# A change to a kernel

A Trainium2 kernel in raw Bass. Each change is traced through the code before it is run; then its result is given, and at the end why.

## The inputs

From the reference program:

~~~python
kernel_name = 'mk_vit_tower_cls_d4_tok_img512_r4_323f3f'
~~~

The reference program's inputs, by name, type and shape:

~~~text
x: float32 [8, 1, 128, 128]
cls_tok: float32 [1, 1, 128]
L0_tok_W1_w: float32 [128, 256]
L0_tok_W1_b: float32 [128]
L0_tok_W1_sw: float32 [128, 256]
L0_tok_W1_sb: float32 [128]
L0_tok_W2_w: float32 [128, 256]
L0_tok_W2_b: float32 [128]
L0_tok_W2_sw: float32 [128, 256]
L0_tok_W2_sb: float32 [128]
L0_tok_W3_w: float32 [128, 128]
L0_tok_W3_b: float32 [128]
L0_tok_eps_in1: float32 [256]
L0_tok_eps_out1: float32 [128]
L0_tok_eps_in2: float32 [256]
L0_tok_eps_out2: float32 [128]
L0_attn_delta_w: float32 [128, 128]
L0_attn_qkv_w: float32 [128, 128]
L0_attn_g1: float32 [16]
L0_attn_g2: float32 [16]
L0_attn_g3: float32 [16]
L0_ffn_g1: float32 [128, 8]
L0_ffn_g2: float32 [8, 128, 8]
L0_ffn_W1: float32 [8, 8, 128, 256]
L0_ffn_b1: float32 [8, 8, 256]
L0_ffn_W2: float32 [8, 8, 256, 128]
L0_ffn_b2: float32 [8, 8, 128]
L1_attn_q_w: float32 [128, 128]
L1_attn_q_b: float32 [128]
L1_attn_q_g: float32 [128]
L1_attn_q_be: float32 [128]
L1_attn_q_m: float32 [128]
L1_attn_q_v: float32 [128]
L1_attn_k_w: float32 [128, 128]
L1_attn_k_b: float32 [128]
L1_attn_k_g: float32 [128]
L1_attn_k_be: float32 [128]
L1_attn_k_m: float32 [128]
L1_attn_k_v: float32 [128]
L1_attn_v_w: float32 [128, 128]
L1_attn_v_b: float32 [128]
L1_attn_v_g: float32 [128]
L1_attn_v_be: float32 [128]
L1_attn_v_m: float32 [128]
L1_attn_v_v: float32 [128]
L1_attn_p_w: float32 [128, 128]
L1_attn_p_b: float32 [128]
L1_attn_p_g: float32 [128]
L1_attn_p_be: float32 [128]
L1_attn_p_m: float32 [128]
L1_attn_p_v: float32 [128]
L1_attn_f1_w: float32 [512, 128]
L1_attn_f1_b: float32 [512]
L1_attn_f1_g: float32 [512]
L1_attn_f1_be: float32 [512]
L1_attn_f1_m: float32 [512]
L1_attn_f1_v: float32 [512]
L1_attn_f2_w: float32 [128, 512]
L1_attn_f2_b: float32 [128]
L1_attn_f2_g: float32 [128]
L1_attn_f2_be: float32 [128]
L1_attn_f2_m: float32 [128]
L1_attn_f2_v: float32 [128]
L1_ffn_W1: float32 [8, 128, 256]
L1_ffn_b1: float32 [8, 256]
L1_ffn_W2: float32 [8, 256, 128]
L1_ffn_b2: float32 [8, 128]
L1_ffn_Wg: float32 [128, 8]
L1_ffn_bg: float32 [8]
L2_attn_W_qkv: float32 [384, 128]
L2_attn_b_qkv: float32 [384]
L2_attn_W_out: float32 [128, 128]
L2_attn_b_out: float32 [128]
L2_ffn_ln_g: float32 [128]
L2_ffn_ln_b: float32 [128]
L2_ffn_w_r: float32 [8, 128]
L2_ffn_b_r: float32 [8]
L2_ffn_W1: float32 [8, 128, 512]
L2_ffn_b1: float32 [8, 512]
L2_ffn_W2: float32 [8, 512, 128]
L2_ffn_b2: float32 [8, 128]
L3_attn_W_qkv: float32 [128, 384]
L3_attn_b_qkv: float32 [384]
L3_attn_W_out: float32 [128, 128]
L3_attn_b_out: float32 [128]
L3_attn_decay_logits: float32 [8]
L3_attn_ln_g: float32 [128]
L3_attn_ln_b: float32 [128]
L3_ffn_gate_w: float32 [16, 128]
L3_ffn_expert_bias: float32 [16]
L3_ffn_shared_gate_up: float32 [256, 128]
L3_ffn_shared_down: float32 [128, 128]
L3_ffn_expert_gate_up: float32 [16, 256, 128]
L3_ffn_expert_down: float32 [16, 128, 128]
~~~

## The kernel

This version passes the check below. Parts that the changes do not touch are left out, as marked.

~~~python
from contextlib import ExitStack
import concourse.bass as bass
import numpy as np
from concourse import mybir
F32 = mybir.dt.float32
F32R = mybir.dt.float32r
BF16 = mybir.dt.bfloat16
ALU = mybir.AluOpType
ACT = mybir.ActivationFunctionType
AX = mybir.AxisListType.X
D = 128
B = 8
# ... lines 13 to 16 left out
N = B * T
HALF = N // 2
HB = B // 2
H = 8
HD = D // H
VW = HD + 1
TT = 104
NT = N // TT
# ... lines 25 to 27 left out
CONST_BLOCKS = [
    ("ident", D), ("mean", D), ("centre", D), ("blk_mean", D), ("blk_one", D), ("blk_kv", D), ("headmask", H),
    ("rev", 16), ("index", T), ("causal", T), ("pos", NPATCH), ("perm", 7 * D), ("eps", 2),
]
CONST_AT = {}
# ... lines 33 to 41 left out
COL = {name: i for i, name in enumerate(COLS)}
# ... lines 43 to 46 left out
MAT = {name: i for i, name in enumerate(MATS)}
MATS_FIRST = MAT["a1q"]
ROUTE_W = [72, 8, 8, 16]
ROUTE_AT = [0, 72, 80, 88]
ROUTES = sum(ROUTE_W)
class Moe:
    def __init__(self, layer, experts, hidden, unroll, gated):
        self.layer, self.E, self.U, self.gated = layer, experts, unroll, gated
        self.cols = 3 * hidden if gated else 2 * hidden + hidden // D
        self.I = experts // unroll
        self.n0 = self.k0 = self.i0 = 0
# ... lines 58 to 64 stand in the diff
MOES = [Moe(0, 64, 256, 4, False), Moe(1, 8, 256, 4, False), Moe(2, 8, 512, 4, False), Moe(3, 16, 128, 4, True)]
for _m, _next in zip(MOES, MOES[1:]):
    _next.n0, _next.k0, _next.i0 = _m.n0 + _m.E, _m.k0 + _m.E * _m.S, _m.i0 + _m.I
def tower(nc, patches, consts, cols_d, mats_d, route_d, rows_eo, bias_rows,
          w_moe, b2_moe, gate_rows, out):
    ctx = ExitStack()
    with ctx:
        def sb(name, shape, dt=F32):
            return ctx.enter_context(nc.sbuf_tensor(name, shape, dt))
        def sem(name):
            return ctx.enter_context(nc.semaphore(name))
        cst = sb("cst", [D, CONST_W])
        def const(name, k=None, w=None):
            at, width = CONST_AT[name]
            if k is not None:
                at, width = at + k * w, w
            return cst[:, at:at + width]
# ... lines 82 to 86 left out
        bias_bc = sb("bias_bc", [D, 32])
        h = sb("h", [D, N])
        xn = sb("xn", [D, N])
        hx = sb("hx", [D, N])
        lnv = sb("lnv", [D, N])
        sq = sb("sq", [D, N])
        rstd = sb("rstd", [D, N])
        t = [sb(f"t{i}", [D, N]) for i in range(10)]
        qm = sb("qm", [D, H, N])
# ... lines 96 to 121 left out
        gates = sb("gates", [TT, NT, 64])
        gT = sb("gT", [64, N])
        cb = sb("cb", [D, 4, N])
        ab = sb("ab", [D, 4, HALF])
        tb = sb("tb", [D, 2, HALF])
        gb = sb("gb", [D, 4, HALF])
        vs = sb("vs", [D, 2, N])
        def eb_of(b):
            return eb[:, b % 2] if b % 4 < 2 else vs[0:T, b % 2, :].rearrange("p (h n) -> p h n", h=H)
        aff = sb("aff", [TT, NT * 16])
        rings = [sb(f"w{m.layer}_sb", [D, m.U, m.cols]) for m in (MOES[0], MOES[2])]
        w_sb = [rings[0], rings[0], rings[1], rings[1]]
        xr = sb("xr", [D, 2, N], F32R)
        wr = sb("wr", [D, 2, 2, max(m.F for m in MOES)], F32R)
        ws_sb = sb("ws_sb", [D, 384])
        b2_sb = [sb(f"b2_{m.layer}", [m.E, D]) for m in MOES[:3]]
        wr_flat = wr[:, :, :, :].rearrange("p a b n -> p (a b n)")
        perm_r = wr_flat[:, 0:7 * D]
        vr = wr_flat[:, 7 * D:7 * D + 2 * N].rearrange("p (a n) -> p a n", a=2)
        PAIR = 2 * HD
# ... lines 142 to 145 left out
        ps = ctx.enter_context(nc.psum_tensor("ps", [D, 8, BANK], F32))
        def pair(k, rows=D):
            return ps[0:rows, 2 * k:2 * k + 2, 0:HALF]
        def two(ap):
            return ap.rearrange("p (a n) -> p a n", a=2)
# ... lines 151 to 154 left out
        noise wn_ready emb_g emb_gate emb_n emb_ng emb_clamped emb_e emb_x emb_proj h_ready
        ln_centred ln_squared ln_var ln_log ln_rstd ln_out ln_post x_split pool_ready gates_stored
        a0_w a0_n a0_qa a0_max a0_inv a0_wsum a0_sq a0_ms a0_log a0_rinv a0_q a0_vF a0_vT a0_vtok a0_scores a0_ea_in a0_eb_in a0_ea a0_eb a0_eT a0_eat a0_v2
        a0_y a0_ytok a0_yT a0_yF a0_out
        bn_std bn_ready a1_qkv a1_v a1_tr a1_ktok a1_vtok a1_kv a1_kvm a1_o a1_orelu a1_p a1_prelu a1_x1
        a1_f1 a1_h1 a1_f2 a1_y
        a2_qkv a2_in a2_prod a2_io a2_rin a2_rin_i a2_rin_o a2_ri a2_rI a2_ksplit a2_vsplit a2_perm a2_prod2 a2_hats a2_sig a2_einp a2_e a2_ks a2_qk a2_A a2_vw a2_vs a2_vse a2_t a2_acc a2_r a2_out
# ... lines 162 to 179 stand in the diff
                return
            eng.wait_ge(s, value)
        block = ctx.enter_context(nc.Block())
        def mat(name):
            return mats[:, MAT[name], :]
        def c_(name):
            return col[:, COL[name]:COL[name] + 1]
        @block.sync
        def _(sp):
            sp.dma_start(col[:, :], cols_d).then_inc(S["ld_noise"], 16)
            sp.dma_start(eo_rows[:, :, :], rows_eo.rearrange("(o a) n -> o a n", o=1).broadcast_to([D, 2, D])).then_inc(S["ld_noise"], 16)
# ... lines 191 to 196 left out
            sp.dma_start(bias_bc[:, :], bias_rows.rearrange("(o n) -> o n", o=1).broadcast_to([D, 32])).then_inc(S["ld_bias"], 16)
            sp.dma_start(mats[:, MATS_FIRST:, :], mats_d[:, MATS_FIRST:, :]).then_inc(S["ld_mat1"], 16)
            for m in MOES:
                L = m.layer
                def load(i, u):
                    e = i * m.U + u + (1 if m.gated else 0)
                    if L > 0 and isinstance(i, int) and i == 0:
                        prev = MOES[L - 1]
                        sp.wait_ge(X["g_used"], prev.k0 + (prev.E - prev.U + u + 1) * prev.S)
                    if not (isinstance(i, int) and i == 0):
                        sp.wait_ge(X["g_used"], ((i - 1) * m.U + u + 1) * m.S + m.k0)
                    src = w_moe[L][e] if isinstance(e, int) else w_moe[L][bass.ds(e, 1)].rearrange("o p n -> p (o n)")
                    sp.dma_start(w_sb[L][:, u, 0:m.cols], src).then_inc(w_loaded[u], 16)
                def load_gates(i, u):
                    sp.dma_start(cb[:, u, :], gate_rows[bass.ds(i * m.U + u + m.n0, 1), :].broadcast_to([D, N])
                                 ).then_inc(gates_loaded[u], 16)
                if m.gated:
                    sp.dma_start(ws_sb[:, :], w_moe[L][0]).then_inc(S["ld_shared"], 16)
                for u in range(m.U):
                    load(0, u)
                sp.wait_ge(rt["rows"], L + 1)
                sp.dma_start(gate_rows[m.n0:m.n0 + m.E, :], gT[0:m.E, :]).then_inc(S["gates_stored"], 16)
                sp.wait_ge(S["gates_stored"], 16 * (L + 1))
# ... lines 220 to 230 left out
            sp.wait_ge(S["h_ready"], 20)
# ... lines 232 to 234 left out
        def _(pe):
            def mm(o, lhsT, rhs, start=True, stop=True, **kw):
                return nc.tensor.matmul(o, lhsT, rhs, start=start, stop=stop, **kw)
            def full(k, lhsT, src, start=True, stop=True):
                for a in range(2):
                    last = mm(ps[:, 2 * k + a, 0:HALF], lhsT, src[:, a * HALF:(a + 1) * HALF], start, stop)
                return last
            def halves(k, lhsT, src, ready):
                for a in range(2):
                    mm(ps[:, 2 * k + a, 0:HALF], lhsT, src[:, a * HALF:(a + 1) * HALF]).then_inc(ready, 1)
            def ln(k, src, ready, value):
                for a in range(2):
                    pe.wait_ge(ready, value - 1 + a)
                    mm(ps[:, a, 0:HALF], const("centre"), src[:, a * HALF:(a + 1) * HALF]).then_inc(S["ln_centred"], 1)
                for a in range(2):
                    pe.wait_ge(S["ln_squared"], 2 * k + a + 1)
                    mm(ps[:, 2 + a, 0:HALF], const("mean"), sq[:, a * HALF:(a + 1) * HALF]).then_inc(S["ln_var"], 1)
# ... lines 252 to 258 left out
            for a in range(2):
                pe.wait_ge(S["emb_x"], a + 1)
                mm(ps[:, 4 + a, 0:HP], mat("w3"), t[4][:, a * HP:(a + 1) * HP]).then_inc(S["emb_proj"], 1)
# ... lines 262 to 266 left out
            for a in range(2):
                pe.wait_ge(S["a0_sq"], a + 1)
                mm(ps[:, 2 + a, 0:HALF], const("blk_mean"), sq[:, a * HALF:(a + 1) * HALF]).then_inc(S["a0_ms"], 1)
# ... lines 270 to 276 left out
            def scores_ij(b):
                wait(pe, S["a0_ea_in"], b)
# ... lines 279 to 287 left out
            def turn(b):
                pe.wait_ge(S["a0_ea"], b + 1)
                wait(pe, S["a0_eat"], b)
                for hh in range(H):
                    last = nc.tensor.transpose(ps[0:T, 4 + hh // 4, (hh % 4) * T:(hh % 4 + 1) * T],
                                               ea[:, b % 2, hh, :], const("ident")[0:T, 0:T])
                last.then_inc(S["a0_eT"], 1)
            def weigh(b):
                pe.wait_ge(S["a0_eat"], b + 1)
                wait(pe, S["a0_ytok"], b - 1)
                for hh in range(H):
                    mm(ps[0:T, 6 + b % 2, hh * VW:(hh + 1) * VW], eat[:, b % 2, hh, :], vtok[:, b, hh, :])
                pe.wait_ge(S["a0_v2"], b + 1)
                for hh in range(H):
                    last = mm(ps[0:T, 6 + b % 2, H * VW + hh * HD:H * VW + (hh + 1) * HD],
# ... lines 303 to 305 left out
            for b in range(-2, B):
# ... lines 307 to 313 left out
                if b + 2 < B:
                    wait(pe, S["a0_eb_in"], b + 2)
# ... lines 316 to 318 left out
            def to_features(done, ready):
                for b in range(B):
                    pe.wait_ge(done, b + 1)
                    last = nc.tensor.transpose(ps[:, b // HB, (b % HB) * T:(b % HB + 1) * T], ytok[:, b, :],
                                               const("ident")[0:T, 0:T])
                last.then_inc(ready, 1)
            to_features(S["a0_ytok"], S["a0_yT"])
            pe.wait_ge(S["a0_yF"], 1)
            halves(1, mat("a0q"), t[3], S["a0_out"])
            def route(m, src, res_src):
                w, at = ROUTE_W[m.layer], ROUTE_AT[m.layer]
                for k in range(NT):
# ... lines 331 to 369 stand in the diff
                    at = 2 * D if m.gated else (m.C + c) * D
                    pe.wait_ge(X["g_ready"], k + 1)
                    mm(ps[:, 6 + a, 0:HALF], W[:, u, at:at + D], gb[:, m.slot(u, s), :], False, final and m.gated).then_inc(X["g_used"], 1)
                AHEAD = 2
                def body(i, final):
# ... lines 375 to 389 stand in the diff
                        body(i, False)
                body(m.I - 1, True)
                if not m.gated:
                    if L == 0:
                        pe.wait_ge(S["ld_bias"], 5 * 16)
                    for a in range(2):
                        mm(ps[:, 6 + a, 0:HALF], b2_sb[L][:, :], gT[0:m.E, a * HALF:(a + 1) * HALF],
                           False, True).then_inc(moe_done, 1)
            def open_sum(m, src, res_src):
                full(3, const("ident"), res_src, True, False)
                if m.gated:
                    pe.wait_ge(S["ld_shared"], 16)
                    for a in range(2):
                        for j in range(2):
                            last = mm(ps[:, 2 + 2 * a + j, 0:HALF], ws_sb[:, j * D:(j + 1) * D], src[:, a * HALF:(a + 1) * HALF])
                        last.then_inc(rt["shared_h"], 1)
            ln(1, h, S["h_ready"], 4)
            pe.wait_ge(S["ln_out"], 4)
            pe.wait_ge(S["ld_bias"], 5 * 16)
            route(MOES[0], xn, h)
            experts(MOES[0], xn)
            ln(2, h, S["h_ready"], 6)
            pe.wait_ge(S["ln_out"], 6)
            pe.wait_ge(S["ld_mat1"], 16)
            def half_mm(bank, lhsT, src, a, start=True, stop=True):
                return mm(ps[:, bank, 0:HALF], lhsT, src[:, a * HALF:(a + 1) * HALF], start, stop)
            for a in range(2):
                for k, name in enumerate(("a1q", "a1k", "a1v")):
                    half_mm(2 * k + a, mat(name), xn, a).then_inc(S["a1_qkv"], 1)
            for a in range(2):
                for k in range(2):
                    pe.wait_ge(S["a1_v"], 3 * a + 2 + k)
                    for c in range(HB):
                        last = nc.tensor.transpose(ps[0:T, 2 * k + a, c * D:(c + 1) * D],
                                                   t[1 + k][:, (a * HB + c) * T:(a * HB + c + 1) * T], const("ident"))
# ... lines 425 to 473 left out
            for j in range(2):
                for a in range(2):
                    pe.wait_ge(S["a2_prod2"], 2 * j + a + 1)
                    half_mm(4 + 2 * j + a, const("blk_one"), t[3 + j], a).then_inc(S["a2_hats"], 1)
# ... lines 478 to 483 left out
            full(1, const("blk_one"), t[3]).then_inc(S["a2_A"], 1)
            pe.wait_ge(S["a2_ksplit"], 2)
            pe.wait_ge(S["a2_perm"], 1)
            shifted(0, 1, xr).then_inc(S["a2_ks"], 1)
            pe.wait_ge(S["a2_sig"], 2)
            shifted(2, 2, xr).then_inc(S["a2_ks"], 1)
            for dlt in range(1, H):
                pe.wait_ge(S["a2_vsplit"], 2)
                wait(pe, S["a2_vse"], dlt - 1)
# ... lines 493 to 495 left out
                full(1, const("blk_one"), t[3 + dlt % 2]).then_inc(S["a2_A"], 1)
                if dlt + 2 < H:
                    shifted(2 * ((dlt + 1) % 2), dlt + 2, xr).then_inc(S["a2_ks"], 1)
# ... lines 499 to 503 left out
            pe.wait_ge(S["h_ready"], 14)
# ... lines 505 to 508 left out
            for k, name in ((1, "a3k"), (0, "a3q"), (2, "a3v")):
                full(k, mat(name), xn).then_inc(S["a3_qkv"], 1)
# ... lines 511 to 516 left out
            def scores3(b):
# ... lines 518 to 520 left out
                wait(pe, S["a3_att"], b - 1)
# ... lines 522 to 527 left out
            for b in range(B):
                if b + 1 < B:
                    scores3(b + 1)
                if b < 2:
                    pe.wait_ge(S["a3_qkc"], 1)
                    wait(pe, S["a3_den_out"], b)
                    mm(ps[:, 7, 0:HALF], const("blk_one"), t[4][:, b * HALF:(b + 1) * HALF]).then_inc(S["a3_den"], 1)
# ... lines 535 to 539 left out
                for hh in range(H):
                    rows = slice(hh // 2 * PAIR, hh // 2 * PAIR + PAIR)
# ... lines 542 to 544 left out
            for a in range(2):
                pe.wait_ge(S["a3_yF"], a + 1)
                mm(ps[:, 4 + a, 0:HALF], mat("a3o"), t[3][:, a * HALF:(a + 1) * HALF]).then_inc(S["a3_out"], 1)
# ... lines 548 to 553 left out
        def _(act):
            def fn(o, i, f, **kw):
                return nc.scalar.activation(o, i, f, **kw)
# ... lines 557 to 560 left out
            def ln(k):
# ... lines 562 to 564 left out
                for a in range(2):
                    act.wait_ge(S["ln_var"], 2 * k + a + 1)
                    fn(half(lnv, a), ps[:, 2 + a, 0:HALF], ACT.Ln, bias=eps_ln).then_inc(S["ln_log"], 1)
# ... lines 568 to 580 left out
            fn(bnst[:, 0, :], col[:, COL["bn_v_q"]:COL["bn_v_q"] + NBN], ACT.Sqrt, bias=eps_ln).then_inc(S["bn_std"], 1)
            nc.scalar.preload_act_table_set("natural_log_exp_and_others")
            for a in range(2):
                act.wait_ge(S["emb_clamped"], a + 1)
                fn(t[2][:, a * HP:(a + 1) * HP], t[0][:, a * HP:(a + 1) * HP], ACT.Exp).then_inc(S["emb_e"], 1)
                fn(t[1][:, a * HP:(a + 1) * HP], ps[:, a, 0:HP], ACT.Identity, bias=small[:, 0:1]).then_inc(S["emb_gate"], 1)
# ... lines 587 to 593 left out
            for a in range(2):
                act.wait_ge(S["a0_ms"], a + 1)
                fn(half(lnv, a), ps[:, 2 + a, 0:HALF], ACT.Ln, bias=eps_rms).then_inc(S["a0_log"], 1)
# ... lines 597 to 600 left out
            fn(decay[:, 0, :], const("index"), ACT.Exp, scale=small[:, 6:7])
            fn(decay[:, 1, :], const("index"), ACT.Exp, scale=small[:, 7:8]).then_inc(S["a3_dec"], 1)
# ... lines 603 to 608 left out
            for b in range(-1, B):
                if 0 <= b:
                    act.wait_ge(S["a0_eT"], b + 1)
                    wait(act, S["a0_y"], b - 1)
                    fn(eat[:, b % 2].rearrange("p (a h) n -> p a (h n)", a=2), pair(2, T), ACT.Copy).then_inc(S["a0_eat"], 1)
                if b + 1 < B:
                    act.wait_ge(S["a0_ea_in"], b + 2)
                    fn(ea[:, (b + 1) % 2], ea[:, (b + 1) % 2], ACT.Exp).then_inc(S["a0_ea"], 1)
                    act.wait_ge(S["a0_eb_in"], b + 2)
                    fn(eb_of(b + 1), eb_of(b + 1), ACT.Exp).then_inc(S["a0_eb"], 1)
            act.wait_ge(S["a0_yT"], 1)
# ... lines 620 to 670 stand in the diff
            ln(2)
            act.wait_ge(S["bn_ready"], 1)
            for a in range(2):
                for k in range(3):
                    act.wait_ge(S["a1_qkv"], 3 * a + k + 1)
                    bn(half(t[k], a), ps[:, 2 * k + a, 0:HALF], k).then_inc(S["a1_v"], 1)
            for a in range(2):
                act.wait_ge(S["a1_tr"], 2 * a + 2)
                fn(vtok1[:, a * HB:(a + 1) * HB, :].rearrange("p b n -> p (b n)"), ps[0:T, 2 + a, :], ACT.Copy).then_inc(S["a1_vtok"], 1)
            for a in range(2):
                act.wait_ge(S["a1_o"], a + 1)
                fn(half(t[3], a), ps[:, 6 + a, 0:HALF], ACT.Relu).then_inc(S["a1_orelu"], 1)
            for a in range(2):
                act.wait_ge(S["a1_p"], a + 1)
                bn(half(t[4], a), ps[:, a, 0:HALF], 3).then_inc(S["a1_prelu"], 1)
            for c in range(NFF1):
                for a in range(2):
                    act.wait_ge(S["a1_f1"], 2 * c + a + 1)
                    bn(half(h1[:, c, :], a), ps[:, 2 + 2 * (c % 2) + a, 0:HALF], 5 + c).then_inc(S["a1_h1"], 1)
            for a in range(2):
# ... lines 691 to 697 stand in the diff
            for a in range(2):
                for k, name in enumerate(("l2bq", "l2bk", "l2bv")):
                    act.wait_ge(S["a2_qkv"], 3 * a + k + 1)
                    fn(half(t[k], a), ps[:, 2 * k + a, 0:HALF], ACT.Identity if k == 2 else ACT.Sigmoid, bias=c_(name)).then_inc(S["a2_in"], 1)
            for a in range(2):
                act.wait_ge(S["a2_rin"], a + 1)
                fn(rin_full[0][:, a * HB:(a + 1) * HB, :].rearrange("p b (h d) -> p (b h) d", h=H),
                   rin[:, 0, a * HB:(a + 1) * HB, :].rearrange("p b h -> p (b h)").unsqueeze(2).broadcast_to([T, HB * H, HD]),
                   ACT.Copy).then_inc(S["a2_rin_i"], 1)
            for a in range(2):
                act.wait_ge(S["a2_ri"], 3 + a)
                fn(half(t[5], a), ps[:, a, 0:HALF], ACT.Copy).then_inc(S["a2_rI"], 1)
            for a in range(2):
                act.wait_ge(S["a2_hats"], a + 1)
                fn(half(t[9], a), ps[:, 4 + a, 0:HALF], ACT.Sigmoid).then_inc(S["a2_sig"], 1)
            nc.scalar.preload_act_table_set("natural_log_exp_and_others")
            for a in range(2):
                act.wait_ge(S["a2_einp"], a + 1)
                fn(half(t[6], a), half(t[6], a), ACT.Exp).then_inc(S["a2_e"], 1)
            for d in range(1, H):
                act.wait_ge(S["a2_vs"], d)
                wait(act, S["a2_t"], d - 1)
# ... lines 720 to 726 stand in the diff
            for k, name in ((1, "l3bk"), (0, "l3bq")):
                act.wait_ge(S["a3_max"], 2 - k)
                fn(two(t[k][:, :]), pair(k), ACT.Exp, bias=c_(name)).then_inc(S["a3_exp"], 1)
            act.wait_ge(S["a3_qkv"], 3)
            fn(two(t[2][:, :]), pair(2), ACT.Identity, bias=c_("l3bv")).then_inc(S["a3_v"], 1)
            act.wait_ge(S["a3_kT"], 1)
            fn(ktok[:, :, :].rearrange("p (a b) n -> p a (b n)", a=2), ps[0:T, 6:8, :], ACT.Copy).then_inc(S["a3_ktok"], 1)
            for a in range(2):
                act.wait_ge(S["a3_q"], a + 2)
                for hh in range(H // 2, H):
                    last = fn(half(qm[:, hh, :], a), half(t[0], a), ACT.Identity, scale=const("headmask")[:, hh:hh + 1])
                last.then_inc(S["a3_qa"], 1)
                if a == 0:
                    act.wait_ge(S["a3_vT"], 1)
                    act.wait_ge(S["a3_zero"], 1)
                    for c in range(2):
                        for odd in range(2):
                            last = fn(vmask[c].rearrange("p b (g o) n -> p (b g) o n", o=2)[:, :, odd, odd * HD:(odd + 1) * HD],
                                      ps[0:T, c, :].rearrange("p (g o d) -> p g o d", o=2, d=HD)[:, :, odd, :], ACT.Copy)
                    last.then_inc(S["a3_vm"], 1)
            for a in range(2):
                act.wait_ge(S["a3_out"], a + 1)
                fn(half(t[4], a), ps[:, 4 + a, 0:HALF], ACT.Identity, bias=c_("l3bo")).then_inc(S["a3_z"], 1)
# ... lines 750 to 756 stand in the diff
            V = nc.vector
            chain = [0]
            def link(ins):
                chain[0] += 1
                ins.then_inc(S["dve_chain"], 1)
                dve.wait_ge(S["dve_chain"], chain[0])
# ... lines 763 to 766 left out
            def bc(ap, *shape):
                return ap.broadcast_to(list(shape))
            def half(ap, a):
                return ap[:, a * HALF:(a + 1) * HALF]
            def per_img(cols_):
                return bc(cols_.unsqueeze(2), D, B, T)
            def pair4(k, rows=D):
                return ps[0:rows, 2 * k:2 * k + 2, 0:HALF].rearrange("p a (b t) -> p a b t", b=HB)
# ... lines 775 to 784 left out
            for l in range(2):
                row = nz[:, 0, 6 + l * D:6 + (l + 1) * D]
                tmp = t[8][:, 0:2 * D].rearrange("p (c n) -> p c n", c=2)
                link(V.tensor_tensor(tmp, mats[:, 4 + 2 * l:6 + 2 * l, :], bc(row.unsqueeze(1), D, 2, D), ALU.mult))
# ... lines 789 to 812 left out
            for a in range(2):
                dve.wait_ge(S["emb_proj"], a + 1)
                V.scalar_tensor_tensor(half(h, a).rearrange("p (b t) -> p b t", b=HB)[:, :, 1:T],
                                       ps[:, 4 + a, 0:HP].rearrange("p (b t) -> p b t", b=HB), c_("b3"),
                                       bc(const("pos").unsqueeze(1), D, HB, NPATCH), ALU.add, ALU.add).then_inc(S["h_ready"], 1)
# ... lines 818 to 856 left out
            def shift(b, pk, j, dst, done, between):
# ... lines 858 to 861 left out
                V.tensor_tensor(dst.rearrange("p (a h) n -> p a h n", a=2), pair4(pk, T),
                                bc(stat.unsqueeze(3), T, 2, HB, T), ALU.subtract).then_inc(done, 1)
# ... lines 864 to 868 left out
            def y_rows(b, eps, extra, ready, done):
                dve.wait_ge(ready, b + 1)
                rows = ps[0:T, 6 + b % 2, 0:H * VW].rearrange("p (h d) -> p h d", h=H)
# ... lines 872 to 877 left out
                link(V.reciprocal(r.unsqueeze(2), den))
                last = V.tensor_tensor(yb, rows[:, :, 0:HD], bc(r.unsqueeze(2), T, H, HD), ALU.mult)
# ... lines 880 to 883 left out
            for b in range(-2, B + 1):
                if b + 2 < B:
                    dve.wait_ge(S["a0_scores"], 2 * (b + 2) + 1)
                    wait(dve, S["a0_eT"], b + 1)
# ... lines 888 to 890 left out
                if b + 2 < B:
                    dve.wait_ge(S["a0_scores"], 2 * (b + 2) + 2)
                    wait(dve, S["a0_y"], b - 1)
# ... lines 894 to 896 left out
            for a in range(2):
                dve.wait_ge(S["a0_out"], a + 1)
                V.tensor_tensor(half(h, a), half(h, a), ps[:, 2 + a, 0:HALF], ALU.add).then_inc(S["h_ready"], 1)
            def split_high(m, i, u):
                n = i * m.U + u
                w, hi = w_sb[m.layer][:, u, 0:m.F], wr[:, u % 2, 0, 0:m.F]
                dve.wait_ge(w_loaded[u], (i + 1 + m.i0) * 16)
                if not (isinstance(n, int) and n < 2):
                    dve.wait_ge(X["h_ready"], (n - 1) * m.S + m.k0)
                V.tensor_copy(hi, w).then_inc(X["w_split_hi"], 1)
            def split_low(m, i, u):
                n = i * m.U + u
                w, hi, lo = w_sb[m.layer][:, u, 0:m.F], wr[:, u % 2, 0, 0:m.F], wr[:, u % 2, 1, 0:m.F]
                dve.wait_ge(X["w_split_hi"], n + 1 + m.n0)
                V.tensor_tensor(lo, w, hi.bitcast(F32), ALU.subtract).then_inc(X["w_split"], 1)
            def route(m):
                R, E = rt, min(m.E, 8) if m.layer == 0 else m.E
                rows = NT * (9 if m.layer == 0 else 1)
# ... lines 915 to 933 stand in the diff
                    return bc(stat.unsqueeze(2), TT, rows, E)
                top = {0: 2, 1: 1, 2: 2, 3: 3}[m.layer]
                rev = bc(revb[:, 0:E].unsqueeze(1), TT, rows, E)
                softmax = m.layer in (0, 2)
                d, e, p1, p2 = (r_s[:, k, 0:rows] for k in (3, 4, 5, 7))
                for j in range(top):
                    last_one = j + 1 == top
                    mx, rk, oh = r_s[:, j, 0:rows], r_top[:, 0:rows], r_oh[j]
                    link(V.tensor_reduce(mx, re(lg), AX, ALU.max))
                    is_top = mark(V.tensor_tensor(re(r_rank), re(lg), along(mx), ALU.is_equal))
                    if softmax and last_one:
                        V.tensor_tensor(d, mx, r_s[:, 0, 0:rows], ALU.subtract).then_inc(R["d"], 1)
                    dve.wait_ge(S["dve_chain"], is_top)
                    ranked = mark(V.tensor_tensor(re(r_rank), re(r_rank), rev, ALU.mult))
                    if m.gated and last_one:
# ... lines 949 to 951 left out
                    if softmax and last_one:
                        dve.wait_ge(R["e"], RT_E[m.layer])
# ... lines 954 to 963 left out
                    if not last_one:
                        link(V.scalar_tensor_tensor(flat, oh[:, 0:n], -1e30, flat, ALU.mult, ALU.add))
                if softmax:
                    link(V.tensor_tensor(re(r_oh[1]), re(r_oh[1]), along(p2), ALU.mult))
                    if m.layer == 2:
                        last = V.tensor_tensor(gates[:, :, 0:E], re(r_oh[0]), re(r_oh[1]), ALU.add)
                    else:
                        link(V.tensor_tensor(re(r_oh[3]), re(r_oh[0]), re(r_oh[1]), ALU.add))
                        g4 = r_oh[3][:, 0:n].rearrange("p (k r e) -> p k r e", k=NT, e=8)
                        last = V.tensor_tensor(gates[:, :, :].rearrange("p k (g e) -> p k g e", g=8), g4[:, :, 1:9, :],
                                               bc(g4[:, :, 0, :].unsqueeze(3), TT, NT, 8, 8), ALU.mult)
                elif m.layer == 1:
                    last = V.tensor_copy(gates[:, :, 0:E], re(r_oh[0]))
                else:
                    link(V.tensor_tensor(re(r_oh[0]), re(r_oh[0]), re(r_oh[2]), ALU.add))
                    link(V.tensor_tensor(re(r_oh[0]), re(r_oh[0]), re(aff), ALU.mult))
                    link(V.tensor_reduce(r_s[:, 3, 0:rows], re(r_oh[0]), AX, ALU.add))
                    link(V.tensor_scalar(r_s[:, 3, 0:rows], r_s[:, 3, 0:rows], 1e-9, None, ALU.add))
# ... lines 982 to 994 stand in the diff
                def body(i, final):
                    for u in range(m.U):
                        n = i * m.U + u
                        for s in range(m.S):
# ... lines 999 to 1006 stand in the diff
                                V.tensor_tensor(tb[:, s, :], cb_a, ps[:, 2 * s + 1, 0:HALF], ALU.mult).then_inc(X["t_ready"], 1)
                                dve.wait_ge(X["t_ready"], k - m.k0 + 1)
                            dve.wait_ge(X["a_ready"], k + 1)
                            wait(dve, X["g_used"], k - 3)
                            V.tensor_tensor(gb[:, m.slot(u, s), :], ab[:, m.slot(u, s), :], tb[:, s, :] if m.gated else cb_a,
                                            ALU.mult).then_inc(X["g_ready"], 1)
                            if not (final and u + LEAD >= m.U):
                                later = (i, u + LEAD) if u + LEAD < m.U else (i + 1, u + LEAD - m.U)
                                if s == 0:
                                    split_high(m, *later)
                                if s == 1:
                                    split_low(m, *later)
# ... lines 1019 to 1023 left out
                for a in range(2):
                    if m.gated:
                        dve.wait_ge(X["g_used"], m.k0 + m.E * m.S - 1 + a)
                    else:
                        dve.wait_ge(moe_done, 2 * L + a + 1)
                    V.tensor_copy(half(h, a), ps[:, 6 + a, 0:HALF]).then_inc(S["h_ready"], 1)
            ln(1)
            route(MOES[0])
            experts(MOES[0])
# ... lines 1033 to 1036 left out
            for a in range(2):
                dve.wait_ge(S["a1_kv"], a + 1)
                V.tensor_tensor(kv[:, a * HB:(a + 1) * HB, :], ps[:, 4 + a, :].rearrange("p (b n) -> p b n", n=D),
                                bc(const("blk_kv").unsqueeze(1), D, HB, D), ALU.mult).then_inc(S["a1_kvm"], 1)
# ... lines 1041 to 1046 left out
            for a in range(2):
                dve.wait_ge(S["a1_y"], a + 1)
                V.tensor_tensor(half(h, a), half(h, a), half(t[6], a), ALU.add).then_inc(S["h_ready"], 1)
# ... lines 1050 to 1105 left out
            for d in range(H):
                if d + 1 < H:
                    dve.wait_ge(S["a2_ks"], d + 1)
                    wait(dve, S["a2_A"], d)
                    V.tensor_tensor(two(t[3 + (d + 1) % 2][:, :]), two(q[:, :]), pair(2 * (d % 2)), ALU.mult).then_inc(S["a2_qk"], 1)
                dve.wait_ge(S["a2_A"], d + 1)
                if d == 0:
                    V.tensor_tensor(two(t[5][:, :]), two(v[:, :]), pair(1), ALU.mult).then_inc(S["a2_t"], 1)
                else:
                    dve.wait_ge(S["a2_vse"], d)
                    wait(dve, S["a2_acc"], d - 2)
                    V.tensor_tensor(two(t[7 + d % 2][:, :]), two(vs[:, d % 2, :]), pair(1), ALU.mult).then_inc(S["a2_t"], 1)
            dve.wait_ge(S["a2_acc"], H - 1)
            V.tensor_tensor(t[5][:, :], t[5][:, :], t[9][:, :], ALU.mult).then_inc(S["a2_r"], 1)
            for a in range(2):
                dve.wait_ge(S["a2_out"], a + 1)
                V.scalar_tensor_tensor(half(h, a), ps[:, 4 + a, 0:HALF], c_("l2bo"), half(h, a),
                                       ALU.add, ALU.add).then_inc(S["h_ready"], 1)
            ln(5)
            dve.wait_ge(S["ln_out"], 12)
            V.tensor_tensor(h[:, :], h[:, :], xn[:, :], ALU.add).then_inc(S["h_ready"], 2)
# ... lines 1127 to 1132 left out
            for k, name in ((1, "l3bk"), (0, "l3bq")):
                dve.wait_ge(S["a3_qkv"], {1: 1, 0: 2}[k])
                V.tensor_scalar(two(t[3 + k][:, :]), pair(k), c_(name), 0.0, ALU.add, ALU.max).then_inc(S["a3_max"], 1)
# ... lines 1136 to 1138 left out
            V.tensor_tensor(img(t[1][:, :]), img(t[1][:, :]), bc(decay[:, 1, :].unsqueeze(1), D, B, T), ALU.mult).then_inc(S["a3_q"], 1)
            dve.wait_ge(S["a3_exp"], 2)
            link(V.scalar_tensor_tensor(t[0][:, :], t[0][:, :], 1.0, t[3][:, :], ALU.min, ALU.add))
            for a in range(2):
                V.tensor_tensor(half(t[0], a).rearrange("p (b t) -> p b t", b=HB), half(t[0], a).rearrange("p (b t) -> p b t", b=HB),
                                bc(decay[:, 0, :].unsqueeze(1), D, HB, T), ALU.mult).then_inc(S["a3_q"], 1)
# ... lines 1145 to 1150 left out
            V.tensor_tensor(two(t[4][:, :]), two(t[0][:, :]), pair(3), ALU.mult).then_inc(S["a3_qkc"], 1)
            for b in range(B):
                dve.wait_ge(S["a3_scores"], b + 1)
                wait(dve, S["a3_y"], b - 1)
# ... lines 1155 to 1170 left out
            V.tensor_tensor(h[:, :], h[:, :], t[5][:, :], ALU.add).then_inc(S["h_ready"], 2)
            ln(9)
            route(MOES[3])
            experts(MOES[3])
        @block.gpsimd
        def _(pool):
# ... lines 1177 to 1183 left out
            for b in range(B):
                pool.wait_ge(S["a0_inv"], b + 1)
                wait(pool, S["a0_y"], b - 1)
                nc.gpsimd.tensor_tensor(vtok2[:, b % 2], vtok[:, b, :, 0:HD],
                                        sm[:, b % 2, 3, :].unsqueeze(2).broadcast_to([T, H, HD]), ALU.mult).then_inc(S["a0_v2"], 1)
            def split_x(m):
                pool.wait_ge(S["x_split"], 2 * m.layer + 1)
                nc.gpsimd.tensor_tensor(xr[:, 1, :], (hx if m.layer == 2 else xn)[:, :], xr[:, 0, :].bitcast(F32),
                                        ALU.subtract).then_inc(S["x_split"], 1)
            split_x(MOES[0])
            split_x(MOES[1])
            pool.wait_ge(S["ld_const"], 16)
            pool.wait_ge(moe_done, 4)
            nc.gpsimd.tensor_copy(perm_r, const("perm")).then_inc(S["a2_perm"], 1)
            pool.wait_ge(S["a2_in"], 5)
            nc.gpsimd.tensor_copy(xr[:, 0, :], t[1][:, :]).then_inc(S["a2_ksplit"], 1)
            pool.wait_ge(S["a2_ksplit"], 1)
            nc.gpsimd.tensor_tensor(xr[:, 1, :], t[1][:, :], xr[:, 0, :].bitcast(F32), ALU.subtract).then_inc(S["a2_ksplit"], 1)
            for d in range(1, H):
                pool.wait_ge(S["a2_t"], d + 1)
                wait(pool, S["a2_acc"], d - 1)
                nc.gpsimd.tensor_tensor(t[5][:, :], t[5][:, :], t[7 + d % 2][:, :], ALU.add).then_inc(S["a2_acc"], 1)
            split_x(MOES[2])
            pool.wait_ge(S["a2_t"], H)
            pool.wait_ge(moe_done, 6)
            for values in vmask:
# ... lines 1210 to 1215 stand in the diff
    def put(name, a):
        at, w = CONST_AT[name]
        c[:a.shape[0], at:at + a.shape[1]] = a
    put("ident", np.eye(D))
    put("mean", np.full((D, D), 1.0 / D))
# ... lines 1221 to 1234 left out
def kernel(**inputs):
# ... lines 1236 to 1276 left out
    route = np.concatenate([x["L0_ffn_g1"], g2, x["L1_ffn_Wg"], x["L2_ffn_w_r"].T, x["L3_ffn_gate_w"].T], axis=1)
# ... lines 1278 to 1304 left out
~~~

## The check

Each version is built for the chip and then run in the instruction-level simulator with its race detector on. The run must end, and the outputs must be finite and agree with the reference within bounds. A version can fail by a data race, a semaphore race, a deadlock, NaN or inf, wrong values, a read of memory that it has not written, or a refusal by the build. The simulator fills memory that was never written with NaN and refuses most reads of bytes that still belong to an earlier tile.

## Change 1, to the kernel above

~~~diff
--- before.py
+++ after.py
@@ -58,7 +58,7 @@
         self.C = hidden // D
         self.F = 2 * hidden if gated else hidden
         self.S = 2 * self.C
-        self.turn_bank = 0 if gated else 2
+        self.early = 2 if gated else 4
     def slot(self, u, s):
         return (u * self.S + s) % 4
 SPREAD = 2
@@ -162,18 +162,18 @@
         a3_qkv a3_v a3_lam a3_lnlam a3_dec a3_max a3_exp a3_q a3_den_out a3_inv a3_qk a3_qa a3_zero a3_vm a3_kT a3_ktok a3_kcum a3_qkc a3_den a3_vT a3_scores a3_att a3_y a3_yF a3_out a3_z
         stored""".split()
         S = {n: sem(n) for n in names}
-        rt = {n: sem(f"route_{n}") for n in ("logits", "aff", "d", "e", "gates", "turned", "rows", "shared_h", "shared_a", "shared_g")}
+        rt = {n: sem(f"route_{n}") for n in ("logits", "logits_read", "d", "e", "gates", "turned", "rows", "shared_h", "shared_a", "shared_g")}
         RT_E = {0: 1, 2: 2, 3: 2}
         moe_done = sem("moe_done")
         X = {n: sem(f"moe_{n}") for n in ("gates_spread", "gates_copied", "h_ready", "a_ready", "t_ready", "g_ready", "g_used",
                                           "w_split", "w_split_hi")}
         w_loaded = [sem(f"w_loaded{u}") for u in range(4)]
         gates_loaded = [sem(f"gates_loaded{u}") for u in range(4)]
-        def gates_there(m, i, u):
+        def gates_there(m, i, u, a):
             if u >= SPREAD:
                 return gates_loaded[u], (i + 1 + m.i0) * 16
             if isinstance(i, int) and i == 0:
-                return X["gates_copied"], SPREAD * m.layer + u + 1
+                return X["gates_copied"], 2 * (SPREAD * m.layer + u) + a + 1
             return gates_loaded[u], (i + m.i0 - m.layer) * 16
         def wait(eng, s, value):
             if isinstance(value, int) and value <= 0:
@@ -331,39 +331,47 @@
                     last = mm(ps[0:TT, 0, k * w:(k + 1) * w], src[:, k * TT:(k + 1) * TT], route_w[:, at:at + w])
                 last.then_inc(rt["logits"], 1)
                 open_sum(m, src, res_src)
-                pe.wait_ge(rt["gates"], m.layer + 1)
-                for k in range(NT):
-                    last = nc.tensor.transpose(ps[0:m.E, m.turn_bank + k // 4, (k % 4) * TT:(k % 4 + 1) * TT],
-                                               gates[:, k, 0:m.E], const("ident")[0:TT, 0:TT])
-                last.then_inc(rt["turned"], 1)
+                pe.wait_ge(S["x_split"], 2 * m.layer + 2)
+                pe.wait_ge(rt["logits_read"], m.layer + 1)
+                for s in range(m.early):
+                    first(m, 0, 0, s)
                 if m.gated:
                     for a in range(2):
                         pe.wait_ge(rt["shared_g"], a + 1)
-                        mm(ps[:, 6 + a, 0:HALF], ws_sb[:, 2 * D:3 * D], gb[:, a, :], False, False).then_inc(rt["shared_h"], 1)
+                        mm(ps[:, 6 + a, 0:HALF], ws_sb[:, 2 * D:3 * D], gb[:, 2 + a, :], False, False).then_inc(rt["shared_h"], 1)
+                pe.wait_ge(rt["gates"], m.layer + 1)
+                for k in range(NT):
+                    last = nc.tensor.transpose(ps[0:m.E, 4 + k // 4, (k % 4) * TT:(k % 4 + 1) * TT],
+                                               gates[:, k, 0:m.E], const("ident")[0:TT, 0:TT])
+                last.then_inc(rt["turned"], 1)
+            def three_pass(m, o, w, c, a):
+                for n, (wh, xh) in enumerate(((0, 0), (0, 1), (1, 0))):
+                    last = mm(o, wr[:, w, wh, c * D:(c + 1) * D], xr[:, xh, a * HALF:(a + 1) * HALF], n == 0, n == 2)
+                return last
+            def spread(m, u):
+                for a in range(2):
+                    wait(pe, X["gates_copied"], 2 * (SPREAD * m.layer + u) - 1 + a)
+                    mm(ps[:, 4 + a, 0:HALF], const("ident")[0:m.E, u:u + 1].broadcast_to([m.E, D]),
+                       gT[0:m.E, a * HALF:(a + 1) * HALF]).then_inc(X["gates_spread"], 1)
+            def first(m, i, u, s):
+                k = (i * m.U + u) * m.S + s + m.k0
+                c, a = s // 2, s % 2
+                if s == 0:
+                    pe.wait_ge(X["w_split"], i * m.U + u + 1 + m.n0)
+                    if isinstance(i, int) and i == 0 and 0 < u < SPREAD:
+                        spread(m, u)
+                if m.gated:
+                    wait(pe, X["a_ready"], k - 1)
+                    wait(pe, X["t_ready"], k - m.k0 - 1)
+                    for j in range(2):
+                        last = three_pass(m, ps[:, 2 * a + j, 0:HALF], u % 2, j, a)
+                else:
+                    wait(pe, X["a_ready"], k - 3)
+                    last = three_pass(m, ps[:, s % 4, 0:HALF], u % 2, c, a)
+                last.then_inc(X["h_ready"], 1)
             def experts(m, src):
                 L = m.layer
                 W = w_sb[L]
-                def three_pass(o, w, c, a):
-                    for n, (wh, xh) in enumerate(((0, 0), (0, 1), (1, 0))):
-                        last = mm(o, wr[:, w, wh, c * D:(c + 1) * D], xr[:, xh, a * HALF:(a + 1) * HALF], n == 0, n == 2)
-                    return last
-                def first(i, u, s):
-                    k = (i * m.U + u) * m.S + s + m.k0
-                    c, a = s // 2, s % 2
-                    if s == 0:
-                        pe.wait_ge(X["w_split"], i * m.U + u + 1 + m.n0)
-                        if isinstance(i, int) and i == 0 and u < SPREAD:
-                            wait(pe, X["gates_copied"], SPREAD * L + u)
-                            full(2, const("ident")[0:m.E, u:u + 1].broadcast_to([m.E, D]), gT[0:m.E, :]).then_inc(X["gates_spread"], 1)
-                    if m.gated:
-                        wait(pe, X["a_ready"], k - 1)
-                        wait(pe, X["t_ready"], k - m.k0 - 1)
-                        for j in range(2):
-                            last = three_pass(ps[:, 2 * a + j, 0:HALF], u % 2, j, a)
-                    else:
-                        wait(pe, X["a_ready"], k - 3)
-                        last = three_pass(ps[:, s % 4, 0:HALF], u % 2, c, a)
-                    last.then_inc(X["h_ready"], 1)
                 def second(i, u, s, final):
                     k = (i * m.U + u) * m.S + s + m.k0
                     c, a = s // 2, s % 2
@@ -375,15 +383,15 @@
                     for u in range(m.U):
                         for s in range(m.S):
                             n = u * m.S + s + AHEAD
-                            if n < m.U * m.S:
-                                first(i, n // m.S, n % m.S)
+                            if isinstance(i, int) and i == 0 and n < m.early:
+                                pass
+                            elif n < m.U * m.S:
+                                first(m, i, n // m.S, n % m.S)
                             elif not final:
-                                first(i + 1, 0, n - m.U * m.S)
+                                first(m, i + 1, 0, n - m.U * m.S)
                             second(i, u, s, final and u == m.U - 1 and s >= m.S - 2)
                 pe.wait_ge(rt["rows"], L + 1)
-                pe.wait_ge(S["x_split"], 2 * L + 2)
-                for s in range(AHEAD):
-                    first(0, 0, s)
+                spread(m, 0)
                 body(0, False)
                 if m.I > 2:
                     with pe.Fori(1, m.I - 1) as i:
@@ -620,51 +628,58 @@
             fn(two(t[3][:, :]), pair(0), ACT.Copy).then_inc(S["a0_yF"], 1)
             def x_ready(m):
                 return {0: (S["ln_out"], 4), 1: (S["ln_out"], 8), 2: (S["ln_post"], 1), 3: (S["ln_out"], 20)}[m.layer]
-            def route(m):
+            def route(m, func):
                 R = rt
                 act.wait_ge(*x_ready(m))
                 fn(xr[:, 0, :], (hx if m.layer == 2 else xn)[:, :], ACT.Copy).then_inc(S["x_split"], 1)
                 if m.gated:
                     act.wait_ge(R["logits"], m.layer + 1)
-                    fn(aff[:, :], ps[0:TT, 0, 0:NT * m.E], ACT.Sigmoid).then_inc(R["aff"], 1)
+                    fn(aff[:, :], ps[0:TT, 0, 0:NT * m.E], ACT.Sigmoid).then_inc(R["logits_read"], 1)
                     nc.scalar.preload_act_table_set("silu_and_others")
                     for a in range(2):
                         act.wait_ge(R["shared_h"], a + 1)
-                        fn(ab[:, a, :], ps[:, 2 + 2 * a, 0:HALF], ACT.Silu).then_inc(R["shared_a"], 1)
+                        fn(ab[:, 2 + a, :], ps[:, 2 + 2 * a, 0:HALF], ACT.Silu)
+                        fn(gb[:, 2 + a, :], ps[:, 3 + 2 * a, 0:HALF], ACT.Copy).then_inc(R["shared_a"], 1)
                 elif m.layer != 1:
                     act.wait_ge(R["d"], RT_E[m.layer])
                     n = NT * 9 if m.layer == 0 else NT
                     fn(r_s[:, 4, 0:n], r_s[:, 3, 0:n], ACT.Exp).then_inc(R["e"], 1)
                     if m.layer == 2:
                         nc.scalar.preload_act_table_set("gelu_and_others")
+                for k in range(2):
+                    activate(m, 0, 0, k, func)
                 act.wait_ge(R["turned"], m.layer + 1)
-                fn(gT[0:m.E, 0:4 * TT], ps[0:m.E, m.turn_bank, 0:4 * TT], ACT.Copy)
-                fn(gT[0:m.E, 4 * TT:N], ps[0:m.E, m.turn_bank + 1, 0:N - 4 * TT], ACT.Copy).then_inc(R["rows"], 1)
+                fn(gT[0:m.E, 0:4 * TT], ps[0:m.E, 4, 0:4 * TT], ACT.Copy)
+                fn(gT[0:m.E, 4 * TT:N], ps[0:m.E, 5, 0:N - 4 * TT], ACT.Copy).then_inc(R["rows"], 1)
+                for k in range(2, m.early):
+                    activate(m, 0, 0, k, func)
+            def activate(m, i, u, s, func):
+                k = (i * m.U + u) * m.S + s + m.k0
+                act.wait_ge(X["h_ready"], k + 1)
+                wait(act, X["g_ready"], k - 3)
+                if m.gated:
+                    fn(ab[:, m.slot(u, s), :], ps[:, 2 * s, 0:HALF], func).then_inc(X["a_ready"], 1)
+                else:
+                    at = 2 * m.C * D + s // 2
+                    bias = w_sb[m.layer][:, u, at:at + 1]
+                    fn(ab[:, s % 4, :], ps[:, s % 4, 0:HALF], func, bias=bias).then_inc(X["a_ready"], 1)
             def experts(m, func):
                 L = m.layer
                 def body(i):
                     for u in range(m.U):
-                        n = i * m.U + u
                         if isinstance(i, int) and i == 0 and u < SPREAD:
-                            act.wait_ge(X["gates_spread"], SPREAD * L + u + 1)
-                            fn(two(cb[:, u, :]), pair(2), ACT.Copy).then_inc(X["gates_copied"], 1)
-                        for s in range(m.S):
-                            k = n * m.S + s + m.k0
-                            act.wait_ge(X["h_ready"], k + 1)
-                            wait(act, X["g_ready"], k - 3)
-                            if m.gated:
-                                fn(ab[:, m.slot(u, s), :], ps[:, 2 * s, 0:HALF], func).then_inc(X["a_ready"], 1)
-                            else:
-                                at = 2 * m.C * D + s // 2
-                                bias = w_sb[L][:, u, at:at + 1]
-                                fn(ab[:, s % 4, :], ps[:, s % 4, 0:HALF], func, bias=bias).then_inc(X["a_ready"], 1)
+                            for a in range(2):
+                                act.wait_ge(X["gates_spread"], 2 * (SPREAD * L + u) + a + 1)
+                                fn(cb[:, u, a * HALF:(a + 1) * HALF], ps[:, 4 + a, 0:HALF], ACT.Copy).then_inc(X["gates_copied"], 1)
+                        for s in range(m.early if isinstance(i, int) and i + u == 0 else 0, m.S):
+                            activate(m, i, u, s, func)
                 body(0)
                 if m.I > 2:
                     with act.Fori(1, m.I - 1) as i:
                         body(i)
                 body(m.I - 1)
             ln(1)
-            route(MOES[0])
+            route(MOES[0], ACT.Relu)
             experts(MOES[0], ACT.Relu)
             def bn(o, i, k):
                 return fn(o, i, ACT.Relu, scale=bns[:, k:k + 1], bias=bnb[:, k:k + 1])
@@ -691,7 +706,7 @@
                 act.wait_ge(S["a1_f2"], a + 1)
                 bn(half(t[6], a), ps[:, 6 + a, 0:HALF], 4).then_inc(S["a1_y"], 1)
             ln(3)
-            route(MOES[1])
+            route(MOES[1], ACT.Relu)
             experts(MOES[1], ACT.Relu)
             ln(4)
             nc.scalar.preload_act_table_set("sigmoid_and_others")
@@ -720,7 +735,7 @@
                 fn(two(vs[:, d % 2, :]), pair(3), ACT.Copy).then_inc(S["a2_vse"], 1)
             ln(5)
             ln(6)
-            route(MOES[2])
+            route(MOES[2], ACT.Gelu)
             experts(MOES[2], ACT.Gelu)
             nc.scalar.preload_act_table_set("natural_log_exp_and_others")
             ln(7)
@@ -750,7 +765,7 @@
             ln(8)
             ln(9)
             nc.scalar.preload_act_table_set("sigmoid_and_others")
-            route(MOES[3])
+            route(MOES[3], ACT.Silu)
             experts(MOES[3], ACT.Silu)
         @block.vector
         def _(dve):
@@ -915,19 +930,27 @@
                 n = rows * E
                 flat = lg[:, 0:n]
                 logits = ps[0:TT, 0, 0:n]
+                for u in range(2 if m.gated else 1):
+                    split_high(m, 0, u)
+                    split_low(m, 0, u)
                 if m.gated:
-                    dve.wait_ge(R["aff"], 1)
+                    dve.wait_ge(R["logits_read"], m.layer + 1)
                     logits = aff[:, :]
                 else:
                     dve.wait_ge(R["logits"], m.layer + 1)
                 if m.layer == 0:
-                    link(V.tensor_copy(flat, logits))
+                    last = V.tensor_copy(flat, logits)
                 else:
                     if m.layer == 1:
                         dve.wait_ge(S["ld_bias"], 5 * 16)
                     at = {1: 0, 2: 8, 3: 16}[m.layer]
-                    link(V.tensor_tensor(flat.rearrange("p (r e) -> p r e", e=E), logits.rearrange("p (r e) -> p r e", e=E),
-                                         bc(bias_bc[0:TT, at:at + E].unsqueeze(1), TT, rows, E), ALU.add))
+                    last = V.tensor_tensor(flat.rearrange("p (r e) -> p r e", e=E), logits.rearrange("p (r e) -> p r e", e=E),
+                                           bc(bias_bc[0:TT, at:at + E].unsqueeze(1), TT, rows, E), ALU.add)
+                if m.gated:
+                    link(last)
+                else:
+                    last.then_inc(R["logits_read"], 1)
+                    dve.wait_ge(R["logits_read"], m.layer + 1)
                 def re(ap):
                     return ap[:, 0:n].rearrange("p (r e) -> p r e", e=E)
                 def along(stat):
@@ -982,13 +1005,6 @@
                     link(V.reciprocal(r_s[:, 4, 0:rows], r_s[:, 3, 0:rows]))
                     last = V.tensor_tensor(gates[:, :, 0:E], re(r_oh[0]), along(r_s[:, 4, 0:rows]), ALU.mult)
                 last.then_inc(R["gates"], 1)
-                if m.gated:
-                    for a in range(2):
-                        dve.wait_ge(R["shared_a"], a + 1)
-                        V.tensor_tensor(gb[:, a, :], ab[:, a, :], ps[:, 3 + 2 * a, 0:HALF], ALU.mult).then_inc(R["shared_g"], 1)
-                for u in range(2 if m.gated else 1):
-                    split_high(m, 0, u)
-                    split_low(m, 0, u)
             def experts(m):
                 L = m.layer
                 LEAD = 2 if m.gated else 1
@@ -999,8 +1015,8 @@
                             k = n * m.S + s + m.k0
                             a = s % 2
                             cb_a = cb[:, u, a * HALF:(a + 1) * HALF]
-                            if s == 0:
-                                dve.wait_ge(*gates_there(m, i, u))
+                            if s == 0 or s == 1 and isinstance(i, int) and i == 0 and u < SPREAD:
+                                dve.wait_ge(*gates_there(m, i, u, a))
                             if m.gated:
                                 dve.wait_ge(X["h_ready"], k + 1)
                                 wait(dve, X["g_ready"], k - 1)
@@ -1210,6 +1226,9 @@
                 last = nc.gpsimd.memset(values, 0.0)
             last.then_inc(S["a3_zero"], 1)
             split_x(MOES[3])
+            for a in range(2):
+                pool.wait_ge(rt["shared_a"], a + 1)
+                nc.gpsimd.tensor_tensor(gb[:, 2 + a, :], gb[:, 2 + a, :], ab[:, 2 + a, :], ALU.mult).then_inc(rt["shared_g"], 1)
 def constants():
     blk = np.kron(np.eye(H), np.ones((HD, HD)))
     c = np.zeros((D, CONST_W), np.float32)
~~~

### Trace

1. Hunks in order.
 - `turn_bank` becomes `early` (4, or 2 if gated).
 - New semaphore `logits_read`; `gates_there` takes `a`, and `gates_copied` is counted twice per expert.
 - PE `route`: early `first` calls (banks 0-3) run before the shared-expert matmul and before the gate transposes, which move to banks 4,5. `spread` writes banks 4,5 by halves.
 - PE `body` skips the early trips.
 - ACT `route(m, func)`: Sigmoid increments `logits_read`; the shared part writes `ab` and `gb` slots 2,3; `activate` runs early.
 - DVE `route`: splits move to the front, and `logits_read` replaces the chain link for the ungated layers.
 - DVE loses the shared product. DVE `experts` waits per half.
 - Pool gains the shared product on `gb`/`ab` slots 2,3.

2. Constants. Offsets follow `_m.k0 + _m.E * _m.S`. S is 4, 4, 8, 2, so k0 is 0, 256, 288, 352. n0 is 0, 64, 72, 80. The gated layer 3 has C=1, E=16 and I=4.

3. Count of `gates_copied`/`gates_spread`. For L=0, u=0 the waits in `spread` are for -1 and 0 and are skipped. For u=1 they are 1 and 2, each met by the ACT copy of the same half, so banks 4 and 5 are reused only after being read. For L=1, u=0 they are 3 and 4, the last layer's copies. ACT waits 1,2,3,4 at L=0. DVE waits `2*(2L+u)+a+1`, which at u=1, a=1 is 4. All consistent; no off-by-one.

4. Could the ungated layers deadlock? PE runs `first` s=0..3 with `a_ready >= k-3`, at most k0, already met. ACT runs `activate` for s=0,1, then waits `turned`. PE sends `turned` after `gates`, and from PE and ACT the DVE needs only logits and, in layers 0 and 2, ACT's `e`, issued before the activates. ACT then finishes s=2,3 and waits `gates_spread`; PE's `spread(m, 0)` needs only `rows`. At u=0, s=2 PE calls `first(u=1, s=0)`, whose `spread(m, 1)` needs copies that ACT makes at the start of its body. For S=8, trips n=2,3 are skipped and n=4 waits `a_ready >= k0+1`. The order runs through.

5. Does early `first` overwrite the logits in bank 0 for the ungated layers? `pe.wait_ge(rt["logits_read"], m.layer + 1)` stands before it, and DVE increments that on the instruction which reads `logits`. In layer 3 the Sigmoid that reads `ps[0:TT, 0, ...]` increments it. Counts 1,2,3,4 match. Bank 0 is closed by that wait.

6. Are the early operands ready? `w_split >= n0+1` comes from `split_low`, now at the front of DVE `route`, after `w_loaded`. `x_split >= 2L+2` covers both halves of `xr`. ACT's bias in `w_sb` follows through `h_ready`, which follows the split and hence the load. Nothing is read before being written.

7. New Pool instruction: operands `gb[:, 2 + a, :]` and `ab[:, 2 + a, :]` are SBUF, legal for an engine that cannot touch PSUM. Its wait `shared_a >= a+1` is raised by the ACT Copy, which follows the Silu on the same queue; the Trainium skill's TensorE page calls the ACT queue strict FIFO. Later, u=1 reuses slots 2,3, but only after `h_ready` for u=1, which PE sends after its `shared_g` matmuls. Those bytes are guarded.

8. Now the PSUM banks of the gated layer. `open_sum` writes the shared hidden values with `ps[:, 2 + 2 * a + j, 0:HALF]`: a=0 in banks 2 and 3, a=1 in banks 4 and 5, then increments `shared_h`. ACT reads them with `ps[:, 2 + 2 * a, 0:HALF]` (Silu) and `ps[:, 3 + 2 * a, 0:HALF]` (Copy). Banks 4,5 are next written by the transposes, which PE issues after `shared_g >= 2`; that follows the ACT reads through Pool. Banks 4,5 are ordered.

9. Banks 2,3: what writes them next? Directly after `open_sum`, PE runs `for s in range(m.early): first(m, 0, 0, s)` with early=2. In `first`, s=0 has a=0 and writes `ps[:, 2 * a + j, 0:HALF]`, banks 0,1. s=1 has a=1 and writes banks 2,3, the very banks of the a=0 shared values.

 Does a wait hold s=1 until ACT has read them? Go through each one.
 - `x_split >= 8`: from Pool's `split_x(MOES[3])`, which precedes the Pool product and needs only ACT's first Copy.
 - `logits_read >= 4`: from the Sigmoid, which ACT issues before `preload_act_table_set` and before the shared Silu.
 - `w_split >= 81`: checked only at s=0; DVE's split has no dependence on ACT's shared read.
 - `wait(pe, X["a_ready"], k - 1)` with k=353: value 352, the total already left by layers 0-2.
 - `wait(pe, X["t_ready"], k - m.k0 - 1)`: value 0, skipped.

 The `shared_g` wait, which would imply the reads, comes after the `first` loop in PE's program. Nothing orders the bank 2,3 writes after ACT's Silu and Copy for a=0.

10. How close in time are they? After the Sigmoid, ACT loads the Silu set, which the Trainium skill's ScalarE page puts at about 1.3 µs plus drain. PE meanwhile issues the six matmuls of s=0 and reaches bank 2. The s=1 writes therefore may land during or before the read of `ps[:, 2, ...]`; if before, `gb` slot 2 would also be built from expert data. The skill's PSUM page says two engines on one bank and quadrant at once raise a collision, with no arbitration. This is an unordered write and read whatever the schedule.

11. Remaining places. Gated early `activate` uses `ab` slots 0,1, disjoint from the shared slots 2,3. The moved DVE splits overwrite `wr` after the previous layer's final `moe_done` and the intervening work. Layer 3 has no cycle: ACT does the shared a=0,1, then s=0,1, and PE gets `shared_g` from Pool. No hang hides the race.

12. Weighing: layers 0-2 trace clean on the printed lines. In layer 3, the PE write of banks 2,3 by `first(m, 0, 0, 1)` has no wait on ACT's shared-expert reads of those banks. Wrong values could follow, but the unordered access comes first. The forecast is a data race on PSUM banks 2 and 3.

Verdict before the run: it fails with a data race (chance of passing: 4 in 100).

### Result

The version failed with a data race.

~~~text
PsumBankConflict: PSUM bank conflict (core 0): Activation READ(ps) and the earlier PE WRITE(ps) both use PSUM bank 2, partitions 0-31, and nothing orders them: the earlier instruction is PE instruction #2112 and engine Activation is only synchronized with PE instructions through #2101.
Prior Instruction I-2248 :  PE Matmult out=[dt.float32@ps_set+1024:[[4096, 128], [1, 260]]] in=[dt.float32r@xr_set+260:[[1040, 128], [1, 260]], dt.float32r@wr_set+512:[[2048, 128], [1, 128]]] start_tensor_calc=False stop_tensor_calc=True tile_size=(128, 128) tile_position=(0, 0) 
Current Instruction I-3488 : ACT Activation wait:S[route_shared_h]>=1 out=[dt.float32@ab_set+520:[[1040, 128], [1, 260]]] in=[dt.float32@ps_set+1024:[[4096, 128], [1, 260]], 0, 1, 0] func=ActivationFunctionType.Silu 
~~~

## Trying a fix

Step 9 found this fault: PE #2112 is the third pass of `first(m, 0, 0, 1)` for j=0, writing bank 2 at `ps_set+1024`; the shared Silu reads it, with Activation synchronized only through #2101. That call must wait until ACT has read banks 2 and 3.

~~~diff
--- before.py
+++ after.py
@@ -335,4 +335,6 @@
                 pe.wait_ge(rt["logits_read"], m.layer + 1)
                 for s in range(m.early):
+                    if m.gated and s == 1:
+                        pe.wait_ge(rt["shared_a"], 1)
                     first(m, 0, 0, s)
                 if m.gated:
~~~

`shared_a` reaches 1 on the Copy out of bank 3, behind the Silu on ACT's in-order queue, so both reads precede the writes. It needs only `shared_h >= 1`, sent earlier by `open_sum`, so no cycle arises. Banks 4 and 5 still wait for `shared_g`, and slots 2 and 3 for `h_ready`. What remains is a second fault hidden behind the first, perhaps in left-out lines; the counts traced clean, so a pass is likely. Chance of passing: 88 in 100.

The patched version passed the check.

The pass confirms that `shared_a` at 1 orders both shared reads before the bank 2 and 3 writes, and that the new wait closes no cycle in the simulator; the patched version was not run on a chip. The patch cures the fault with one wait in the gated layer. It holds the s=1 matmuls, and what PE issues after them, until ACT has loaded the Silu set and finished both a=0 shared reads; s=0 still runs early.

## Why change 1 failed

The rule is the one named in step 10: two engines must not access one bank and quadrant at once, and the hardware does not arbitrate. Before the change, `first` stood in `experts`, behind PE's `shared_g` and `rows` waits, which follow ACT's shared reads. A chip could suffer a collision, or ACT could read expert data in place of shared values (not run).

The trace in hindsight. The forecast was right. Step 9 decided it, by going through every wait before s=1. The run bears it out for bank 2; bank 3 is not in the message, but the same missing order covers it. The patched version passes, which supports, for the simulator, the closures of bank 0 and of banks 4 and 5, the half counts and the absence of a cycle. Step 11's remark on the moved splits rested partly on unprinted "intervening work". No second fault was named.

To carry over. When matmuls are moved ahead of a wait, list the PSUM banks they write, for each branch of the code, and check that some wait orders them after every other engine's last access to each bank.
